# A change to a kernel

A Trainium2 kernel in raw Bass for eight cores. Each change is traced through the code before it is run; then its result is given, and at the end why.

## The inputs

From the reference program:

~~~python
kernel_name = 'mk_recurrent_d1_jaxref_1024_3e0338'
def setup_inputs(seed: int = 0):
    np.random.seed(seed)
    _w = jnp.asarray
    def _L0_attn_setup():
        import jax, jax.numpy as jnp
        import numpy as np
        B, S, D = (8, 2048, 1024)
        key = jax.random.key(seed)
        k1, k2, k3, k4 = jax.random.split(key, 4)
        return {'hidden_states': jax.random.normal(k1, (B, S, D), dtype=jnp.float32), 'w_dec_attn': jax.random.normal(k2, (D, D), dtype=jnp.float32), 'w_out': jax.random.normal(k3, (D, 2 * D), dtype=jnp.float32) * 0.02, 'b_out': jnp.zeros((D,), dtype=jnp.float32)}
    _L0_attn_in = _L0_attn_setup()
    def _L0_ffn_setup():
        import jax, jax.numpy as jnp
        import numpy as np
        HIDDEN = 1024
        INTER = 4096
        N_EXPERTS = 8
        TOP_K = 2
        INIT_STD = 0.02
        key = jax.random.key(seed)
        ks = jax.random.split(key, 6)
        x = jax.random.normal(ks[0], (2, 1024, HIDDEN), dtype=jnp.float32)
        Wg = jax.random.normal(ks[1], (N_EXPERTS, HIDDEN), dtype=jnp.float32) * INIT_STD
        W1 = jax.random.normal(ks[2], (N_EXPERTS, HIDDEN, INTER), dtype=jnp.float32) * INIT_STD
        b1 = jnp.zeros((N_EXPERTS, INTER), dtype=jnp.float32)
        W2 = jax.random.normal(ks[3], (N_EXPERTS, INTER, HIDDEN), dtype=jnp.float32) * INIT_STD
        b2 = jnp.zeros((N_EXPERTS, HIDDEN), dtype=jnp.float32)
        return {'x': x, 'Wg': Wg, 'W1': W1, 'b1': b1, 'W2': W2, 'b2': b2}
    _L0_ffn_in = _L0_ffn_setup()
    _d = {
        "L0_attn_hidden_states": _L0_attn_in["hidden_states"],
        "L0_attn_w_dec_attn": _L0_attn_in["w_dec_attn"],
        "L0_attn_w_out": _L0_attn_in["w_out"],
        "L0_attn_b_out": _L0_attn_in["b_out"],
        "L0_ffn_Wg": _L0_ffn_in["Wg"],
        "L0_ffn_W1": _L0_ffn_in["W1"],
        "L0_ffn_b1": _L0_ffn_in["b1"],
        "L0_ffn_W2": _L0_ffn_in["W2"],
        "L0_ffn_b2": _L0_ffn_in["b2"],
    }
    _x0 = _d["L0_attn_hidden_states"]
    _d["L0_attn_hidden_states"] = jax.random.normal(jax.random.fold_in(jax.random.key(seed), 1), (2, 8192, 1024), dtype=_x0.dtype)
    del _x0
    return _d
~~~

## The kernel

This version passes the check below. Parts that the changes do not touch are left out, as marked.

~~~python
from contextlib import ExitStack
import numpy as np
import ml_dtypes
import concourse.bass as bass
import concourse.mybir as mybir
from concourse.bass_utils import run_bass_kernel_spmd
F32 = mybir.dt.float32
BF16 = mybir.dt.bfloat16
I32 = mybir.dt.int32
U8 = mybir.dt.uint8
AF = mybir.ActivationFunctionType
ALU = mybir.AluOpType
AX = mybir.AxisListType
D = 1024
NE = 8
S = 8192
TQ = 2048
NQT = 16
NEG = -3.0e38
KB = 1024
NB = 24
WID = [128 if b % 3 == 1 else 256 for b in range(NB)]
TILE0 = [sum(WID[:b]) // 128 for b in range(NB + 1)]
NTILE = TILE0[NB]
NSLOT = NTILE * 128
NPC = 32
NWROW = NE * 16 * 128
UNITS = [(c2, qt) for c2 in range(8) for qt in range(2 * c2, NQT)]
NU = len(UNITS)
PAIR_U0 = [min(u for u in range(NU) if UNITS[u][0] == c) for c in range(8)] + [NU]
def n_chunks(u):
    c2, qt = UNITS[u]
    return 1 if qt == 2 * c2 else 2
def is_last(u):
    c2, qt = UNITS[u]
    return qt // 2 == c2
def _plan():
    order, unit = [(c, j) for c in range(2) for j in (1, 2, 3)], [-1] * 6
    of7 = [(c, j) for c in (14, 15) for j in (1, 2, 3)]
    for p in range(7):
        u0, n = PAIR_U0[p], 16 - 2 * p
        if p < 6:
            order += [(c, j) for c in (2 * p + 2, 2 * p + 3) for j in (1, 2, 3)]
            unit += [u0 + i * (n - 2) // 6 for i in range(6)]
        if p >= 4:
            order += of7[2 * (p - 4):2 * (p - 4) + 2]
            unit += [u0 + (n - 2 if p < 6 else 0) + i for i in range(2)]
    return order, unit
ORDER, BEGIN = _plan()
NFIRST = NQT + 6
NXT = NQT + len(ORDER)
READY = [NQT + 1 + max(i for i, (c, _) in enumerate(ORDER) if c // 2 == p) for p in range(8)]
def key_tiles(u):
    return [NQT + i for i, at in enumerate(BEGIN) if at == u]
def build_nc():
    nc = bass.Bass("TRN2", target_bir_lowering=False)
    def din(name, shape, dt=F32):
        return nc.dram_tensor(name, shape, dt, kind="ExternalInput").ap()
    def scratch(name, shape, dt=BF16):
        return nc.dram_tensor(name, shape, dt, kind="Internal").ap()
    d_xq, d_xk = din("xq", [TQ, D]), din("xk", [S - TQ, D])
    d_mask = din("masks", [2, 128, 512], BF16)
    d_wdec, d_wout = din("w_dec", [8, 128, D]), din("w_out", [16, 128, D])
    d_bout, d_wg = din("b_out", [1, D]), din("WgT", [128, 64])
    d_w1, d_w2 = din("W1r", [NWROW + 128, 2048]), din("W2r", [NWROW + 128, 2048])
# ... lines 66 to 69 left out
    d_y = nc.dram_tensor("y", [TQ, D], F32, kind="ExternalOutput").ap()
    d_xs, d_os = scratch("x_sorted", [NSLOT, D]), scratch("o_sorted", [NSLOT, D])
    d_xT, d_xn = scratch("xT_own", [128, NQT * D]), scratch("xn_own", [128, NQT * D])
    d_ctx = scratch("ctx_own", [TQ, D])
    with ExitStack() as stack:
        e = stack.enter_context
        def sem(name):
            return e(nc.semaphore(name))
        rA = e(nc.sbuf_tensor("rA", [128, 32 * KB], U8))
        rB = e(nc.sbuf_tensor("rB", [128, 32 * KB], U8))
        rC = e(nc.sbuf_tensor("rC", [128, 64 * KB], U8))
        rD = e(nc.sbuf_tensor("rD", [128, 64 * KB], U8))
        idb = e(nc.sbuf_tensor("idb", [128, 128], BF16))
        cb = e(nc.sbuf_tensor("cb", [128, 256], BF16))
        cf = e(nc.sbuf_tensor("cf", [128, 64], F32))
        masks = e(nc.sbuf_tensor("masks_sb", [128, 1024], BF16))
        wgT = e(nc.sbuf_tensor("wgT", [128, 64], BF16))
        stats = e(nc.sbuf_tensor("stats", [128, 64], F32))
        nm = e(nc.sbuf_tensor("nm", [128, 128], F32))
        alpha = e(nc.sbuf_tensor("alpha", [128, 128], F32))
        rsum = e(nc.sbuf_tensor("rsum", [128, 128], F32))
        lsum = e(nc.sbuf_tensor("lsum", [128, 32], F32))
        pbuf = e(nc.sbuf_tensor("pbuf", [128, 2 * 1024], BF16))
        ptb = e(nc.sbuf_tensor("ptb", [128, 1024], BF16))
        cnb = e(nc.sbuf_tensor("cnb", [128, 1024], BF16))
        slot1 = e(nc.sbuf_tensor("slot1", [128, 16], I32))
        slot2 = e(nc.sbuf_tensor("slot2", [128, 16], I32))
        widx = e(nc.sbuf_tensor("widx", [128, NB * 16], I32))
        zero = cnb
        gw = e(nc.sbuf_tensor("gw", [128, 32], F32))
        b1s = e(nc.sbuf_tensor("b1s", [128, 96], F32))
        gate_b = e(nc.sbuf_tensor("gate_b", [128, 128], BF16))
        def part(r, lo, size, dt):
            return r[:, lo:lo + size].bitcast(dt)
        xT = part(rA, 0, 32 * KB, BF16)
        q_fm = part(rB, 0, 32 * KB, BF16)
        ctx = part(rC, 0, 64 * KB, F32)
        wdec = part(rC, 16 * KB, 16 * KB, BF16)
        xn_tm = part(rC, 32 * KB, 32 * KB, BF16)
        h_sb = [part(rC, 0, 16 * KB, BF16), part(rB, 0, 16 * KB, BF16)]
        wout = [part(rB, (16 + i * 2) * KB, 2 * KB, BF16) for i in range(8)]
        wout += [part(rC, i * 2 * KB, 2 * KB, BF16) for i in range(8)]
        xg = [part(rA, 12 * KB, 4 * KB, BF16), part(rC, 44 * KB, 4 * KB, BF16)]
        ost = [part(rC, 20 * KB + i * 2 * KB, 2 * KB, BF16) for i in range(4)]
        c_at = [(rD, c % 4 * 16 * KB) for c in range(14)] + [(rC, 0), (rC, 16 * KB)]
        kfm = [part(r, lo, 8 * KB, BF16) for r, lo in c_at]
        ktm = [part(r, lo + 8 * KB, 8 * KB, BF16) for r, lo in c_at]
        xst = [part(rD, (32 + i * 4) * KB, 4 * KB, F32) for i in range(4)]
        xst += [part(rC, i * 4 * KB, 4 * KB, F32) for i in range(4)]
        xst += [part(rA, i * 4 * KB, 4 * KB, F32) for i in range(3)]
        ring = [part(rA, (16 + i * 4) * KB, 4 * KB, BF16) for i in range(4)]
        ring += [part(rC, (32 + i * 4) * KB, 4 * KB, BF16) for i in range(3)]
        ring += [part(rD, (32 + i * 4) * KB, 4 * KB, BF16) for i in range(8)]
        ring += [part(rD, i * 4 * KB, 4 * KB, BF16) for i in range(8)]
        ring += [part(rA, i * 4 * KB, 4 * KB, BF16) for i in range(3)]
        ring += [part(rC, 16 * KB, 4 * KB, BF16), part(rC, 28 * KB, 4 * KB, BF16)]
        ring += [part(rC, (48 + i * 4) * KB, 4 * KB, BF16) for i in range(4)]
# ... lines 127 to 130 left out
        f_ctx = [part(rD, (56 + i * 2) * KB, 2 * KB, BF16) for i in range(4)]
        f_cT = [part(rA, (16 + i * 2) * KB, 2 * KB, BF16) for i in range(2)]
        f_gT = part(rA, 20 * KB, 4 * KB, BF16)
        f_b2, f_bo = part(rA, 24 * KB, 2 * KB, BF16), part(rA, 26 * KB, 2 * KB, BF16)
        f_th = [part(rC, (32 + i * 2) * KB, 2 * KB, BF16) for i in range(2)]
        f_sg = [part(rC, (36 + i * 2) * KB, 2 * KB, BF16) for i in range(2)]
# ... lines 137 to 145 left out
        rst, tie, thr1, thr2 = cf_r[:, 0:128], cf_r[:, 128:256], cf_r[:, 256:272], cf_r[:, 272:280]
        pairs_of, place40, count24 = cf_r[:, 280:312], cf_r[:, 312:352], cf_r[:, 352:376]
        own24, first8 = cf_r[:, 376:400], cf_r[:, 400:408]
        def xs_at(i):
            return (i % 8, i // 8 + 1) if i < NFIRST else (8 + (i - NFIRST) % 3, (i - NFIRST) // 3 + 1)
        psS = e(nc.psum_tensor("psS", [128, 2048], F32))
        psX = e(nc.psum_tensor("psX", [128, 1024], F32))
        psT = e(nc.psum_tensor("psT", [128, 1024], BF16))
        psK = e(nc.psum_tensor("psK", [128, 1024], BF16))
        TK = [psT, psK]
        HB = [psT[:, :].bitcast(F32), psK[:, :].bitcast(F32)]
        psO = [psS[:, 0:1024], psS[:, 1024:2048], psX[:, :]]
        l_c, l_k, l_wg = sem("l_c"), sem("l_k"), sem("l_wg")
        l_wdec = [sem("l_wdec0"), sem("l_wdec1")]
        l_x = [sem(f"l_x{i}") for i in range(11)]
        l_own = [sem("l_own0"), sem("l_own1")]
        l_w = [sem(f"l_w{i}") for i in range(NPC)]
        l_xg, l_b1 = [sem("l_xg0"), sem("l_xg1")], sem("l_b1")
        l_wo, l_fc = sem("l_wo"), sem("l_fc")
        l_f = [sem(f"l_f{i}") for i in range(4)]
        l_fx, l_o = [sem(f"l_fx{i}") for i in range(4)], [sem(f"l_o{i}") for i in range(4)]
        o_fill, o_sc, o_xT, o_xn, o_ctx = (sem(n) for n in ("o_fill", "o_sc", "o_xT", "o_xn", "o_ctx"))
        o_os = [sem(f"o_os{i}") for i in range(4)]
        o_y = [sem(f"o_y{i}") for i in range(4)]
        t_xT, t_q, t_lg, t_rt, t_gT = (sem(n) for n in ("t_xT", "t_q", "t_lg", "t_rt", "t_gT"))
        t_s, t_p, t_pv = sem("t_s"), sem("t_p"), sem("t_pv")
        t_h, t_w, t_o = sem("t_h"), sem("t_w"), sem("t_o")
        t_cT, t_out, t_yb = sem("t_cT"), sem("t_out"), sem("t_yb")
        v_step, v_zero, v_var, v_xT = sem("v_step"), sem("v_zero"), sem("v_var"), sem("v_xT")
        v_mask, v_gd, v_cnt, v_gT, v_slot, v_widx = (
            sem(n) for n in ("v_mask", "v_gd", "v_cnt", "v_gT", "v_slot", "v_widx"))
        v_nm, v_cx, v_cn, v_b1 = sem("v_nm"), sem("v_cx"), sem("v_cn"), sem("v_b1")
        v_o, v_cT, v_y, v_out = sem("v_o"), sem("v_cT"), sem("v_y"), sem("v_out")
        a_step, a_xn, a_q, a_ge = sem("a_step"), sem("a_xn"), sem("a_q"), sem("a_ge")
        a_e, a_p, a_h, a_ta, a_si = sem("a_e"), sem("a_p"), sem("a_h"), sem("a_ta"), sem("a_si")
        block = e(nc.Block())
        @block.sync
        def _(sp):
            def load_x(i):
                sl, turn = xs_at(i)
                if turn > 1:
                    sp.wait_ge(a_xn, i - 7 if i < NFIRST else i - 2)
                src = d_xq[i * 128:(i + 1) * 128, :] if i < 16 else d_xk[(3 * ORDER[i - 16][0] + ORDER[i - 16][1] - 1) * 128:
                                                                         (3 * ORDER[i - 16][0] + ORDER[i - 16][1]) * 128, :]
                sp.dma_start(out=xst[sl], in_=src).then_inc(l_x[sl], 16)
            load_x(0)
            sp.dma_start(out=cf[:, :], in_=d_cf[:, 0:64]).then_inc(l_c, 16)
            sp.dma_start(out=idb[:, :], in_=d_idb).then_inc(l_c, 16)
            for i in range(1, 4):
                load_x(i)
# ... lines 196 to 202 left out
            for i in range(16, NFIRST):
                load_x(i)
            sp.wait_ge(v_xT, 2)
            for c in range(2):
                sp.dma_start(out=ktm[c][:, 0:1024], in_=xn_tm[:, c * 1024:(c + 1) * 1024]).then_inc(l_own[0], 16)
                sp.dma_start(out=kfm[c][:, 0:1024], in_=xT[:, c * 1024:(c + 1) * 1024]).then_inc(l_own[0], 16)
            sp.wait_ge(v_xT, 8)
            sp.dma_start(out=d_xT[:, 0:8192], in_=xT[:, 0:8192]).then_inc(o_xT, 16)
            sp.wait_ge(t_q, 16)
            sp.wait_ge(t_lg, 8)
            sp.wait_ge(o_xT, 16)
            sp.wait_ge(l_own[0], 64)
            for i in key_tiles(0) + key_tiles(1):
                load_x(i)
            sp.wait_ge(a_xn, 16)
            sp.dma_start(out=d_xn, in_=xn_tm).then_inc(o_xn, 16)
            sp.wait_ge(v_xT, 16)
            sp.dma_start(out=d_xT[:, 8192:16384], in_=xT[:, 8192:16384]).then_inc(o_xT, 16)
            def load_own(p):
                for c in (2 * p, 2 * p + 1):
                    sp.dma_start(out=ktm[c][:, 0:1024], in_=d_xn[:, c * 1024:(c + 1) * 1024]).then_inc(l_own[p % 2], 16)
                    sp.dma_start(out=kfm[c][:, 0:1024], in_=d_xT[:, c * 1024:(c + 1) * 1024]).then_inc(l_own[p % 2], 16)
            def load_xg(b):
                if b >= 2:
                    sp.wait_ge(t_h, 32 * (b - 1))
                sp.dma_start_transpose(out=xg[b % 2][:, 0:8 * WID[b]].rearrange("p (c n) -> p c n", c=8),
                                       in_=d_xs[TILE0[b] * 128:TILE0[b + 1] * 128, :]).then_inc(l_xg[b % 2], 16)
            for u in range(NU):
                if u + 2 < NU:
                    for i in key_tiles(u + 2):
                        load_x(i)
                if u == 4:
                    sp.wait_ge(a_xn, NFIRST)
                    sp.wait_ge(v_widx, 1)
                    sp.wait_ge(o_xn, 16)
                    sp.wait_ge(o_xT, 2 * 16)
                    load_own(1)
                for p in range(2, 7):
                    if u == PAIR_U0[p - 1] + 1:
                        sp.wait_ge(t_pv, PAIR_U0[p - 1])
                        load_own(p)
                if u == PAIR_U0[5] + 2:
                    sp.wait_ge(v_cn, 8)
                    sp.wait_ge(l_own[1], 3 * 64)
                    load_own(7)
                if u == 16:
                    sp.wait_ge(o_sc, 32 * 16)
                    sp.wait_ge(t_q, 32)
                    sp.wait_ge(t_lg, 16)
                    load_xg(0)
                    sp.dma_start(out=b1all, in_=d_b1).then_inc(l_b1, 16)
                if u == PAIR_U0[5] + 3:
                    sp.wait_ge(v_cn, 12)
                    load_xg(1)
                if is_last(u):
                    qt = UNITS[u][1]
                    sp.wait_ge(v_cn, qt + 1)
                    sp.dma_start(out=d_ctx[qt * 128:(qt + 1) * 128, :], in_=cnb[:, :]).then_inc(o_ctx, 16)
            def load_f(qt):
                sl = qt % 4
                sp.dma_start(out=f_xT[sl], in_=d_xT[:, qt * 1024:(qt + 1) * 1024]).then_inc(l_f[sl], 16)
                sp.dma_start(out=f_ctx[sl], in_=d_ctx[qt * 128:(qt + 1) * 128, :]).then_inc(l_f[sl], 16)
            def load_fx(qt):
                sp.dma_start(out=f_x[qt % 4], in_=d_xq[qt * 128:(qt + 1) * 128, :]).then_inc(l_fx[qt % 4], 16)
            for b in range(NB):
                if b + 2 < NB:
                    load_xg(b + 2)
                if b == NB - 1:
                    sp.wait_ge(t_h, NB * 32)
                    sp.wait_ge(o_ctx, NQT * 16)
                    for qt in range(4):
                        load_f(qt)
                    for qt in range(4):
                        load_fx(qt)
                for n in range(TILE0[b], TILE0[b + 1]):
                    sp.wait_ge(v_o, n + 1)
                    sp.dma_start(out=d_os[n * 128:(n + 1) * 128, :], in_=ost[n % 4]).then_inc(o_os[n % 4], 16)
            for qt in range(NQT):
                sl = qt % 4
                if qt >= 1 and qt + 3 < NQT:
                    sp.wait_ge(o_y[(qt - 1) % 4], 16 * ((qt - 1) // 4 + 1))
                    load_fx(qt + 3)
                if qt + 4 < NQT:
                    sp.wait_ge(t_out, qt + 1)
                    load_f(qt + 4)
# ... lines 288 to 292 left out
        def _(g):
            last_slot, last_w = g.to_reg(NSLOT - 1), g.to_reg(NWROW - 1)
            g.dma_start(out=wgT[:, :], in_=d_wg).then_inc(l_wg, 16)
            g.wait_ge(l_x[1], 16)
            for fc in range(8):
                g.dma_start(out=wdec[:, fc * 1024:(fc + 1) * 1024], in_=d_wdec[fc]).then_inc(l_wdec[fc // 4], 16)
            g.wait_ge(l_x[xs_at(NFIRST - 1)[0]], 16 * xs_at(NFIRST - 1)[1])
            g.wait_ge(v_zero, 1)
            nr = NSLOT // 128
            xs3 = d_xs.rearrange("(p r) d -> p r d", p=128)
            for i in range(6):
                lo, hi = nr * i // 6, nr * (i + 1) // 6
# ... lines 305 to 307 left out
            g.wait_ge(o_fill, 6 * 16)
            for tt in range(NQT):
                for sl in (slot1, slot2):
                    g.indirect_dma_start(
                        out=d_xs, out_offset=bass.IndirectOffsetOnAxis(ap=sl[:, tt:tt + 1], axis=0),
                        in_=xn_tm[:, tt * 1024:(tt + 1) * 1024], in_offset=None,
                        bounds_check=last_slot).then_inc(o_sc, 16)
            g.wait_ge(v_widx, 1)
            g.wait_ge(t_q, 32)
            g.wait_ge(t_lg, 16)
            g.wait_ge(o_xT, 2 * 16)
            def fetch(b, k):
                j = b * 16 + k % 16
                g.indirect_dma_start(
                    out=ring[k], out_offset=None, in_=d_w1 if k < 16 else d_w2,
                    in_offset=bass.IndirectOffsetOnAxis(ap=widx[:, j:j + 1], axis=0),
                    bounds_check=last_w, oob_is_err=False).then_inc(l_w[k], 16)
            for k in range(NPC):
                if k == 4:
                    g.wait_ge(v_cn, 12)
                elif k == 7:
                    g.wait_ge(t_pv, PAIR_U0[6])
                elif k == 15:
                    g.wait_ge(t_pv, PAIR_U0[7])
                elif k == 23:
                    g.wait_ge(a_xn, NXT)
                elif k == 26:
                    g.wait_ge(t_pv, NU)
                elif k == 28:
                    g.wait_ge(v_cn, NQT)
                fetch(0, k)
            for b in range(NB):
                if b == 2:
                    g.wait_ge(t_s, NU)
                    for fc in range(8):
                        g.dma_start(out=wout[fc], in_=d_wout[fc]).then_inc(l_wo, 16)
                for k in range(16):
                    if b + 1 < NB:
                        g.wait_ge(t_h, b * 32 + 2 * k + 2)
                        fetch(b + 1, k)
                    if b:
                        g.wait_ge(t_w, (b - 1) * 16 + k + 1)
                        fetch(b, 16 + k)
            g.wait_ge(t_h, NB * 32)
            g.wait_ge(t_w, (NB - 1) * 16)
            g.dma_start(out=f_b2[0:8, :], in_=d_b2).then_inc(l_fc, 16)
            g.dma_start(out=f_bo[0:1, :], in_=d_bout).then_inc(l_fc, 16)
            for fc in range(8, 16):
                g.dma_start(out=wout[fc], in_=d_wout[fc]).then_inc(l_wo, 16)
            g.wait_ge(t_w, NB * 16)
            for i in range(4):
                g.wait_ge(o_os[i], 16 * (NTILE // 4))
            for qt in range(NQT):
                if qt >= 4:
                    g.wait_ge(v_y, 2 * (qt - 3))
# ... lines 363 to 368 left out
        def _(t):
            def turn(i):
                t.wait_ge(a_xn, i + 1)
                if i < NFIRST:
                    bank = TK[i % 2]
                    if i >= 2:
                        t.wait_ge(v_xT, i - 1)
                else:
                    bank = psK
                    t.wait_ge(v_xT, i)
                if i < 16:
                    src = xn_tm[:, i * 1024:(i + 1) * 1024]
                else:
                    c, j = ORDER[i - 16]
                    src = ktm[c][:, j * 1024:(j + 1) * 1024]
                for fc in range(8):
                    x = t.transpose(bank[:, fc * 128:(fc + 1) * 128], src[:, fc * 128:(fc + 1) * 128], idb[:, :])
                x.then_inc(t_xT, 1)
# ... lines 387 to 389 left out
            for half in range(2):
                t.wait_ge(l_wdec[half], 4 * 16)
            for n in range(32):
                ts, fcp = divmod(n, 8)
                if fcp == 0:
                    t.wait_ge(v_xT, 4 * ts + 4)
                if n >= 4:
                    t.wait_ge(a_q, n - 3)
# ... lines 398 to 405 left out
                elif n < 16:
                    if n == 12:
                        t.wait_ge(l_wg, 16)
                    for qt in range(4 * (n - 12), 4 * (n - 12) + 4):
                        t.wait_ge(v_xT, qt + 1)
                        for fc in range(8):
                            x = t.matmul(psX[:, qt * 8:(qt + 1) * 8],
# ... lines 413 to 425 left out
            def scores(u, c):
                c2, qt = UNITS[u]
                if c >= n_chunks(u):
                    return
                if c == 0:
                    t.wait_ge(v_xT, READY[c2])
                    t.wait_ge(l_own[c2 % 2], 64 * (c2 // 2 + 1))
                    if u >= 2:
                        t.wait_ge(a_e, u - 1)
                keys = kfm[2 * c2 + c].rearrange("p (t c n) -> p t c n", t=4, c=8)
                for fc in range(8):
                    x = t.matmul(psS[:, (u % 2) * 1024 + c * 512:(u % 2) * 1024 + (c + 1) * 512],
                                 q_fm[:, fc * 2048 + qt * 128: fc * 2048 + (qt + 1) * 128],
                                 keys[:, :, fc, :], start=(fc == 0), stop=(fc == 7))
                if c == n_chunks(u) - 1:
                    x.then_inc(t_s, 1)
            def turn_p(u):
                t.wait_ge(a_e, u + 1)
                if u:
                    t.wait_ge(a_p, u)
                for k in range(4 * n_chunks(u)):
                    x = t.transpose(psT[:, k * 128:(k + 1) * 128],
                                    pbuf[:, (u % 2) * 1024 + k * 128:(u % 2) * 1024 + (k + 1) * 128], idb[:, :])
                x.then_inc(t_p, 1)
            def pv(u):
                c2, qt = UNITS[u]
                nk = 4 * n_chunks(u)
                t.wait_ge(a_p, u + 1)
                if u:
                    t.wait_ge(v_cx, u)
                else:
                    t.wait_ge(v_cnt, 1)
                for k in range(nk):
                    for dh in range(2):
                        x = t.matmul(psX[:, dh * 512:(dh + 1) * 512], ptb[:, k * 128:(k + 1) * 128],
                                     ktm[2 * c2 + k // 4][:, (k % 4) * 1024 + dh * 512:
                                                          (k % 4) * 1024 + (dh + 1) * 512],
                                     start=(k == 0), stop=(k == nk - 1))
                x.then_inc(t_pv, 1)
            t.wait_ge(a_q, 32)
            scores(0, 0)
            scores(0, 1)
            for u in range(NU):
                new = key_tiles(u - 1) if u else []
                if u + 1 < NU:
                    scores(u + 1, 0)
                turn_p(u)
                if u + 1 < NU:
                    scores(u + 1, 1)
                for i in new[0:1]:
                    turn(i)
                pv(u)
                for i in new[1:]:
                    turn(i)
            def first(b, ich):
                wid, k = WID[b], ich // 2
                if ich == 0:
                    t.wait_ge(l_xg[b % 2], 16 * (b // 2 + 1))
                if ich % 2 == 0:
                    t.wait_ge(l_w[k], 16 * (b + 1))
                m = b * 32 + ich
                if m >= 2:
                    t.wait_ge(a_h, m - 1)
                elif m == 0:
                    t.wait_ge(a_p, NU)
                    t.wait_ge(v_xT, NXT)
                for fc in range(8):
                    x = t.matmul(HB[ich % 2][:, 0:wid],
                                 ring[k][:, fc * 256 + (ich % 2) * 128: fc * 256 + (ich % 2 + 1) * 128],
                                 xg[b % 2][:, fc * wid:(fc + 1) * wid], start=(fc == 0), stop=(fc == 7))
                x.then_inc(t_h, 1)
            def second(b, ich):
                wid, ntt, n = WID[b], WID[b] // 128, 16 + ich // 2
                if ich % 2 == 0:
                    t.wait_ge(l_w[n], 16 * (b + 1))
                t.wait_ge(a_h, b * 32 + ich + 1)
                for k in range(ntt):
                    tile = TILE0[b] + k
                    if ich == 0:
                        if tile >= 3:
                            t.wait_ge(v_o, tile - 2)
                        else:
                            t.wait_ge(v_cx, NU)
                    for dh in range(2):
                        x = t.matmul(psO[tile % 3][:, dh * 512:(dh + 1) * 512],
                                     h_sb[b % 2][:, ich * wid + k * 128: ich * wid + (k + 1) * 128],
                                     ring[n][:, (ich % 2) * 1024 + dh * 512:(ich % 2) * 1024 + (dh + 1) * 512],
                                     start=(ich == 0), stop=(ich == 31))
                    if ich == 31 and k < ntt - 1:
                        x.then_inc(t_o, 1)
                if ich % 2 == 1:
                    x.then_inc(t_w, 1)
            for ich in range(32):
                first(0, ich)
            for b in range(NB):
                for i in range(34):
                    if b == NB - 1 and i == 4:
                        t.wait_ge(a_h, NB * 32)
                        for qt in range(NQT):
                            x = t.transpose(TK[qt // 8][0:8, qt % 8 * 128:(qt % 8 + 1) * 128],
                                            gate_b[:, qt * 8:(qt + 1) * 8], idb[:, :])
                            if qt % 8 == 7:
                                x.then_inc(t_gT, 1)
                    if b + 1 < NB and i < 32:
                        first(b + 1, i)
                    if i >= 2:
                        second(b, i - 2)
            def turn_c(qt):
                sl = qt % 2
                t.wait_ge(l_f[qt % 4], 32 * (qt // 4 + 1))
                if qt >= 2:
                    t.wait_ge(v_cT, qt - 1)
                else:
                    t.wait_ge(v_gT, qt + 1)
                for fc in range(8):
                    x = t.transpose(TK[sl][:, fc * 128:(fc + 1) * 128], f_ctx[qt % 4][:, fc * 128:(fc + 1) * 128],
                                    idb[:, :])
                x.then_inc(t_cT, 1)
            turn_c(0)
            t.wait_ge(l_wo, 16 * 16)
            t.wait_ge(l_fc, 2 * 16)
            t.wait_ge(v_o, NTILE)
            for qt in range(NQT):
                sl = qt % 2
                if qt >= 2:
                    t.wait_ge(a_ta, qt - 1)
                if qt + 1 < NQT:
                    turn_c(qt + 1)
                if qt:
# ... lines 555 to 558 left out
                x.then_inc(t_yb, 1)
                for src in range(2):
                    if src:
                        t.wait_ge(v_cT, qt + 1)
                    lhs = f_cT[sl] if src else f_xT[qt % 4]
                    for fc in range(8):
                        for dh in range(2):
                            t.matmul(psS[:, sl * 1024 + dh * 512: sl * 1024 + (dh + 1) * 512],
# ... lines 567 to 574 left out
        def _(v):
            steps = [0]
            def step(inst):
                inst.then_inc(v_step, 1)
                steps[0] += 1
                v.wait_ge(v_step, steps[0])
            def stat(i):
                so = (i % 4) * 16
                sl, turn = xs_at(i)
                v.wait_ge(l_x[sl], 16 * turn)
                if i >= 4:
                    v.wait_ge(a_xn, i - 3)
                step(v.bn_stats(stats[:, so:so + 6], xst[xs_at(i)[0]][:, 0:512]))
                step(v.bn_stats(stats[:, so + 6:so + 12], xst[xs_at(i)[0]][:, 512:1024]))
                step(v.bn_aggr(stats[:, so + 12:so + 14], stats[:, so:so + 12]))
                v.tensor_tensor(stats[:, so + 12:so + 14], stats[:, so + 12:so + 14], mp1, ALU.mult).then_inc(v_var, 1)
            def evac(i):
                v.wait_ge(t_xT, i + 1)
                bank = TK[i % 2] if i < NFIRST else psK
                if i < 16:
                    v.tensor_copy(xT[:, i * 1024:(i + 1) * 1024], bank[:, :]).then_inc(v_xT, 1)
                else:
                    c, j = ORDER[i - 16]
                    v.tensor_copy(kfm[c][:, j * 1024:(j + 1) * 1024], bank[:, :]).then_inc(v_xT, 1)
            v.memset(zero[:, :], 0.0).then_inc(v_zero, 1)
            step(v.memset(alpha[:, :], 0.0))
# ... lines 601 to 605 left out
            def arr(k):
                return rt[:, k * 128:(k + 1) * 128]
            def te(a):
                return a.rearrange("p (t e) -> p t e", e=8)
            def by_t(a):
                return a.unsqueeze(2).to_broadcast([128, 16, 8])
# ... lines 612 to 627 left out
            step(v.tensor_copy(L, psX[:, 0:128]))
            def choose(src, m, r, oh):
                step(v.reduce_max(m, te(src), axis=AX.X))
                step(v.tensor_tensor(te(eq), te(src), by_t(m), ALU.is_ge))
                step(v.tensor_tensor(eq, eq, tie, ALU.mult))
                step(v.reduce_max(r, te(eq), axis=AX.X))
                step(v.tensor_tensor(te(oh), te(eq), by_t(r), ALU.is_equal))
# ... lines 635 to 658 left out
            def grid(n, m):
                return big[:, 0:n * m].rearrange("p (n m) -> p n m", m=m)
            def rows_of(a, n, m):
                return a.unsqueeze(2).to_broadcast([128, n, m])
            def cols_of(a, n, m):
                return a.unsqueeze(1).to_broadcast([128, n, m])
# ... lines 665 to 711 left out
            def tables():
# ... lines 713 to 728 left out
                step(v.scalar_tensor_tensor(w5, ebf2.unsqueeze(2).to_broadcast([128, NB, 16]), 2048.0,
                                            pidx.unsqueeze(1).to_broadcast([128, NB, 16]), ALU.mult, ALU.add))
                v.tensor_scalar_min(widx[:, :], wide[:, 0:16 * NB], cf[:, 4:5]).then_inc(v_widx, 1)
            def softmax(u):
                c2, qt = UNITS[u]
                k = qt * 8 + c2
                sc = psS[:, (u % 2) * 1024:(u % 2) * 1024 + 512 * n_chunks(u)]
                v.wait_ge(t_s, u + 1)
                if is_last(u):
                    dg = sc[:, 512 * (n_chunks(u) - 1):512 * n_chunks(u)]
                    step(v.tensor_tensor(dg, dg, masks[:, 0:512] if qt == 0 else masks[:, 512:1024], ALU.add))
                mx = lsum[:, 16 + u % 2:17 + u % 2]
                step(v.reduce_max(mx, sc, axis=AX.X))
                if c2 == 0:
                    v.tensor_scalar_mul(nm[:, k:k + 1], mx, -1.0).then_inc(v_nm, 1)
                else:
                    v.scalar_tensor_tensor(nm[:, k:k + 1], mx, -1.0, nm[:, k - 1:k], ALU.mult, ALU.min).then_inc(v_nm, 1)
            def rescale(u):
                c2, qt = UNITS[u]
                k = qt * 8 + c2
                c_t = ctx[:, qt * 1024:(qt + 1) * 1024]
                v.wait_ge(t_pv, u + 1)
                if c2 == 0:
                    if qt == 0:
                        v.wait_ge(a_xn, NFIRST)
                    elif qt == 4:
                        v.wait_ge(t_q, 32)
                    elif qt == 8:
                        v.wait_ge(o_sc, 32 * 16)
                        v.wait_ge(o_xn, 16)
                        v.wait_ge(l_own[0], 64)
                    v.tensor_copy(c_t, psX[:, :]).then_inc(v_cx, 1)
                else:
                    v.scalar_tensor_tensor(c_t, c_t, alpha[:, k:k + 1], psX[:, :], ALU.mult, ALU.add).then_inc(v_cx, 1)
                if is_last(u):
                    step(v.tensor_tensor_scan(lsum[:, 0:c2 + 1], alpha[:, qt * 8:k + 1], rsum[:, qt * 8:k + 1], 0.0,
                                              ALU.mult, ALU.add))
                    step(v.reciprocal(lsum[:, 8:9], lsum[:, c2:c2 + 1]))
                    v.wait_ge(v_cx, u + 1)
                    if qt:
                        v.wait_ge(o_ctx, 16 * qt)
                    else:
                        v.wait_ge(o_fill, 6 * 16)
                    v.tensor_scalar_mul(cnb[:, :], c_t, lsum[:, 8:9]).then_inc(v_cn, 1)
            v.wait_ge(l_k, 4 * 16)
            softmax(0)
            for u in range(NU):
                new = key_tiles(u - 1) if u else []
                if u + 1 < NU:
                    softmax(u + 1)
                if u == 0:
                    tables()
                for i in key_tiles(u):
                    stat(i)
                for i in new[0:1]:
                    evac(i)
                rescale(u)
                for i in new[1:]:
                    evac(i)
            def b1_of(b):
                hot = stats[:, 0:8]
                step(v.tensor_scalar(hot, iota8, ebf[:, b:b + 1], None, ALU.is_equal))
                step(v.tensor_tensor(b1tmp.rearrange("p (i e) -> p i e", e=8), b1all.rearrange("p (i e) -> p i e", e=8),
                                     hot.unsqueeze(1).to_broadcast([128, 32, 8]), ALU.mult))
                if b >= 3:
                    v.wait_ge(a_h, 32 * (b - 2))
                v.reduce_sum(b1s[:, (b % 3) * 32:(b % 3 + 1) * 32], b1tmp.rearrange("p (i e) -> p i e", e=8),
                             axis=AX.X).then_inc(v_b1, 1)
                v.wait_ge(v_b1, b + 1)
            v.wait_ge(l_b1, 16)
            v.wait_ge(t_p, NU)
            b1_of(0)
            b1_of(1)
            for b in range(NB):
                if b + 2 < NB:
                    b1_of(b + 2)
                if b == NB - 1:
                    for half in range(2):
                        v.wait_ge(t_gT, half + 1)
                        v.tensor_copy(f_gT[0:8, half * 1024:(half + 1) * 1024], TK[half][0:8, :]).then_inc(v_gT, 1)
                for k in range(WID[b] // 128):
                    n = TILE0[b] + k
                    if WID[b] == 256 and k == 0:
                        v.wait_ge(t_o, TILE0[b] - b + 1)
                    else:
                        v.wait_ge(t_w, (b + 1) * 16)
                    if n >= 4:
                        v.wait_ge(o_os[n % 4], 16 * (n // 4))
                    v.tensor_copy(ost[n % 4], psO[n % 3]).then_inc(v_o, 1)
            def evac_c(qt):
                sl = qt % 2
                v.wait_ge(t_cT, qt + 1)
                if qt >= 2:
                    v.wait_ge(t_out, qt - 1)
                v.tensor_copy(f_cT[sl], TK[sl][:, :]).then_inc(v_cT, 1)
            evac_c(0)
            for qt in range(NQT):
                sl, sf = qt % 2, qt % 4
                if qt + 1 < NQT:
                    evac_c(qt + 1)
                v.wait_ge(t_yb, qt + 1)
# ... lines 830 to 842 left out
        def _(s):
            steps = [0]
            def step(inst):
                inst.then_inc(a_step, 1)
                steps[0] += 1
                s.wait_ge(a_step, steps[0])
            def norm(i):
# ... lines 850 to 857 left out
                else:
# ... lines 859 to 862 left out
                    elif 4 <= c < 14:
                        s.wait_ge(t_pv, PAIR_U0[c // 2 - 1])
                    elif c >= 14:
                        s.wait_ge(v_cn, 8)
                s.activation(dst, xst[xs_at(i)[0]], AF.Identity, scale=var, bias=nb).then_inc(a_xn, 1)
            s.wait_ge(l_c, 2 * 16)
            for i in range(5):
# ... lines 870 to 880 left out
            def softmax(u):
                c2, qt = UNITS[u]
                k = qt * 8 + c2
                w = 512 * n_chunks(u)
                s.wait_ge(v_nm, u + 1)
                if c2:
                    s.activation(alpha[:, k:k + 1], nm[:, k - 1:k], AF.Exp, scale=-1.0, bias=nm[:, k:k + 1])
                if u >= 2:
                    s.wait_ge(t_p, u - 1)
                s.activation(pbuf[:, (u % 2) * 1024:(u % 2) * 1024 + w], psS[:, (u % 2) * 1024:(u % 2) * 1024 + w],
                             AF.Exp, bias=nm[:, k:k + 1], accum_out=rsum[:, k:k + 1]).then_inc(a_e, 1)
            def copy_p(u):
                w = 512 * n_chunks(u)
                s.wait_ge(t_p, u + 1)
                if u:
                    s.wait_ge(t_pv, u)
                s.copy(ptb[:, 0:w], psT[:, 0:w]).then_inc(a_p, 1)
            softmax(0)
            for u in range(NU):
# ... lines 900 to 904 left out
            for b in range(NB):
                s.wait_ge(v_b1, b + 1)
                if b == 0:
                    s.wait_ge(t_pv, NU)
                elif b == 1:
                    s.wait_ge(t_s, NU)
                else:
                    s.wait_ge(t_w, (b - 1) * 16)
                for ich in range(32):
                    s.wait_ge(t_h, b * 32 + ich + 1)
                    s.activation(h_sb[b % 2][:, ich * WID[b]:(ich + 1) * WID[b]], HB[ich % 2][:, 0:WID[b]], AF.Gelu,
                                 bias=b1s[:, (b % 3) * 32 + ich:(b % 3) * 32 + ich + 1]).then_inc(a_h, 1)
            s.wait_ge(t_w, NB * 16)
            for qt in range(NQT):
                sl = qt % 2
# ... lines 920 to 927 left out
    def arr(name):
        return np.ascontiguousarray(np.asarray(inputs[name]), dtype=np.float32)
    def rows(w):
        out = np.zeros((NWROW + 128, 2048), dtype=np.float32)
        out[:NWROW] = w.reshape(NWROW, 2048)
        return out
# ... lines 934 to 968 left out
    for core in range(8):
# ... lines 970 to 982 left out
def kernel(**inputs):
    if "full" not in _nc_cache:
        _nc_cache["full"] = build_nc()
    nc = _nc_cache["full"]
    in_maps = _host_inputs(inputs)
    res = run_bass_kernel_spmd(nc, in_maps, core_ids=list(range(8)))
    out = np.empty((2, S, D), dtype=np.float32)
    for core in range(8):
        s, m = core // 4, core % 4
        out[s].reshape(16, 4, 128, D)[:, m] = res.results[core]["y"].reshape(16, 128, D)
    return out
~~~

## The check

Each version is built for the chip and then run in the instruction-level simulator with its race detector on. The run must end, and the outputs must be finite and agree with the reference within bounds. A version can fail by a data race, a semaphore race, a deadlock, NaN or inf, wrong values, a read of memory that it has not written, or a refusal by the build. The simulator fills memory that was never written with NaN and refuses most reads of bytes that still belong to an earlier tile.

## Change 1, to the kernel above

~~~diff
--- before.py
+++ after.py
@@ -50,6 +50,8 @@
 NFIRST = NQT + 6
 NXT = NQT + len(ORDER)
 READY = [NQT + 1 + max(i for i, (c, _) in enumerate(ORDER) if c // 2 == p) for p in range(8)]
+X_UNITS = [40, 41]
+DONE = {u: NQT + sum(1 for at in BEGIN if at < u) for u in X_UNITS}
 def key_tiles(u):
     return [NQT + i for i, at in enumerate(BEGIN) if at == u]
 def build_nc():
@@ -110,6 +112,8 @@
         wout = [part(rB, (16 + i * 2) * KB, 2 * KB, BF16) for i in range(8)]
         wout += [part(rC, i * 2 * KB, 2 * KB, BF16) for i in range(8)]
         xg = [part(rA, 12 * KB, 4 * KB, BF16), part(rC, 44 * KB, 4 * KB, BF16)]
+        xr0 = [part(rA, (28 + i * 2) * KB, 2 * KB, BF16) for i in range(2)]
+        xr = [ptb[:, :], cnb[:, :]]
         ost = [part(rC, 20 * KB + i * 2 * KB, 2 * KB, BF16) for i in range(4)]
         c_at = [(rD, c % 4 * 16 * KB) for c in range(14)] + [(rC, 0), (rC, 16 * KB)]
         kfm = [part(r, lo, 8 * KB, BF16) for r, lo in c_at]
@@ -155,12 +159,15 @@
         TK = [psT, psK]
         HB = [psT[:, :].bitcast(F32), psK[:, :].bitcast(F32)]
         psO = [psS[:, 0:1024], psS[:, 1024:2048], psX[:, :]]
+        def x_bank(b):
+            return psO[TILE0[b - 1] % 3 if b > 1 else 2][:, 0:512].bitcast(BF16)
         l_c, l_k, l_wg = sem("l_c"), sem("l_k"), sem("l_wg")
         l_wdec = [sem("l_wdec0"), sem("l_wdec1")]
         l_x = [sem(f"l_x{i}") for i in range(11)]
         l_own = [sem("l_own0"), sem("l_own1")]
         l_w = [sem(f"l_w{i}") for i in range(NPC)]
-        l_xg, l_b1 = [sem("l_xg0"), sem("l_xg1")], sem("l_b1")
+        l_xr, l_b1 = [sem("l_xr0"), sem("l_xr1")], sem("l_b1")
+        t_xg, v_xg = sem("t_xg"), sem("v_xg")
         l_wo, l_fc = sem("l_wo"), sem("l_fc")
         l_f = [sem(f"l_f{i}") for i in range(4)]
         l_fx, l_o = [sem(f"l_fx{i}") for i in range(4)], [sem(f"l_o{i}") for i in range(4)]
@@ -222,11 +229,11 @@
                 for c in (2 * p, 2 * p + 1):
                     sp.dma_start(out=ktm[c][:, 0:1024], in_=d_xn[:, c * 1024:(c + 1) * 1024]).then_inc(l_own[p % 2], 16)
                     sp.dma_start(out=kfm[c][:, 0:1024], in_=d_xT[:, c * 1024:(c + 1) * 1024]).then_inc(l_own[p % 2], 16)
-            def load_xg(b):
-                if b >= 2:
-                    sp.wait_ge(t_h, 32 * (b - 1))
-                sp.dma_start_transpose(out=xg[b % 2][:, 0:8 * WID[b]].rearrange("p (c n) -> p c n", c=8),
-                                       in_=d_xs[TILE0[b] * 128:TILE0[b + 1] * 128, :]).then_inc(l_xg[b % 2], 16)
+            def load_xr(n):
+                sl = n % 2
+                if n >= 4:
+                    sp.wait_ge(t_xg, n - 1)
+                sp.dma_start(out=xr[sl], in_=d_xs[n * 128:(n + 1) * 128, :]).then_inc(l_xr[sl], 16)
             for u in range(NU):
                 if u + 2 < NU:
                     for i in key_tiles(u + 2):
@@ -249,11 +256,9 @@
                     sp.wait_ge(o_sc, 32 * 16)
                     sp.wait_ge(t_q, 32)
                     sp.wait_ge(t_lg, 16)
-                    load_xg(0)
+                    for k in range(2):
+                        sp.dma_start(out=xr0[k], in_=d_xs[k * 128:(k + 1) * 128, :]).then_inc(l_xr[k], 16)
                     sp.dma_start(out=b1all, in_=d_b1).then_inc(l_b1, 16)
-                if u == PAIR_U0[5] + 3:
-                    sp.wait_ge(v_cn, 12)
-                    load_xg(1)
                 if is_last(u):
                     qt = UNITS[u][1]
                     sp.wait_ge(v_cn, qt + 1)
@@ -264,9 +269,13 @@
                 sp.dma_start(out=f_ctx[sl], in_=d_ctx[qt * 128:(qt + 1) * 128, :]).then_inc(l_f[sl], 16)
             def load_fx(qt):
                 sp.dma_start(out=f_x[qt % 4], in_=d_xq[qt * 128:(qt + 1) * 128, :]).then_inc(l_fx[qt % 4], 16)
+            sp.wait_ge(t_pv, NU)
+            sp.wait_ge(o_ctx, NQT * 16)
+            load_xr(2)
             for b in range(NB):
                 if b + 2 < NB:
-                    load_xg(b + 2)
+                    for n in range(TILE0[b + 2], TILE0[b + 3]):
+                        load_xr(n)
                 if b == NB - 1:
                     sp.wait_ge(t_h, NB * 32)
                     sp.wait_ge(o_ctx, NQT * 16)
@@ -323,7 +332,9 @@
                     in_offset=bass.IndirectOffsetOnAxis(ap=widx[:, j:j + 1], axis=0),
                     bounds_check=last_w, oob_is_err=False).then_inc(l_w[k], 16)
             for k in range(NPC):
-                if k == 4:
+                if k == 3:
+                    g.wait_ge(t_xg, 2)
+                elif k == 4:
                     g.wait_ge(v_cn, 12)
                 elif k == 7:
                     g.wait_ge(t_pv, PAIR_U0[6])
@@ -462,11 +473,30 @@
                                                           (k % 4) * 1024 + (dh + 1) * 512],
                                      start=(k == 0), stop=(k == nk - 1))
                 x.then_inc(t_pv, 1)
+            def turn_x(b, k):
+                n = TILE0[b] + k
+                if b == 0:
+                    src = xr0[k]
+                    t.wait_ge(l_xr[k], 16)
+                else:
+                    src = xr[n % 2]
+                    t.wait_ge(l_xr[n % 2], 16 * (n // 2 + 1))
+                    t.wait_ge(v_xg, n)
+                    if b < 3:
+                        t.wait_ge(v_cx, NU)
+                    else:
+                        t.wait_ge(v_o, TILE0[b - 1] - 2)
+                bank = psK if b == 0 else x_bank(b)
+                for fc in range(8):
+                    x = t.transpose(bank[:, fc * 128:(fc + 1) * 128], src[:, fc * 128:(fc + 1) * 128], idb[:, :])
+                x.then_inc(t_xg, 1)
             t.wait_ge(a_q, 32)
             scores(0, 0)
             scores(0, 1)
             for u in range(NU):
                 new = key_tiles(u - 1) if u else []
+                if u - 1 in X_UNITS:
+                    t.wait_ge(v_xg, X_UNITS.index(u - 1) + 1)
                 if u + 1 < NU:
                     scores(u + 1, 0)
                 turn_p(u)
@@ -477,10 +507,13 @@
                 pv(u)
                 for i in new[1:]:
                     turn(i)
+                if u in X_UNITS:
+                    t.wait_ge(v_xT, DONE[u])
+                    turn_x(0, X_UNITS.index(u))
             def first(b, ich):
                 wid, k = WID[b], ich // 2
                 if ich == 0:
-                    t.wait_ge(l_xg[b % 2], 16 * (b // 2 + 1))
+                    t.wait_ge(v_xg, TILE0[b + 1])
                 if ich % 2 == 0:
                     t.wait_ge(l_w[k], 16 * (b + 1))
                 m = b * 32 + ich
@@ -517,6 +550,8 @@
                     x.then_inc(t_w, 1)
             for ich in range(32):
                 first(0, ich)
+                if ich == 16:
+                    turn_x(1, 0)
             for b in range(NB):
                 for i in range(34):
                     if b == NB - 1 and i == 4:
@@ -528,6 +563,8 @@
                                 x.then_inc(t_gT, 1)
                     if b + 1 < NB and i < 32:
                         first(b + 1, i)
+                    if b + 2 < NB and i in (8, 20) and (i - 8) // 12 < WID[b + 2] // 128:
+                        turn_x(b + 2, (i - 8) // 12)
                     if i >= 2:
                         second(b, i - 2)
             def turn_c(qt):
@@ -770,6 +807,14 @@
                     else:
                         v.wait_ge(o_fill, 6 * 16)
                     v.tensor_scalar_mul(cnb[:, :], c_t, lsum[:, 8:9]).then_inc(v_cn, 1)
+            def evac_x(b, k):
+                n = TILE0[b] + k
+                dst = xg[b % 2][:, 0:8 * WID[b]].rearrange("p (c n) -> p c n", c=8)[:, :, k * 128:(k + 1) * 128]
+                v.wait_ge(t_xg, n + 1)
+                if b >= 2 and k == 0:
+                    v.wait_ge(t_h, 32 * (b - 1))
+                bank = psK if b == 0 else x_bank(b)
+                v.tensor_copy(dst, bank[:, :].rearrange("p (c n) -> p c n", c=8)).then_inc(v_xg, 1)
             v.wait_ge(l_k, 4 * 16)
             softmax(0)
             for u in range(NU):
@@ -785,6 +830,8 @@
                 rescale(u)
                 for i in new[1:]:
                     evac(i)
+                if u in X_UNITS:
+                    evac_x(0, X_UNITS.index(u))
             def b1_of(b):
                 hot = stats[:, 0:8]
                 step(v.tensor_scalar(hot, iota8, ebf[:, b:b + 1], None, ALU.is_equal))
@@ -799,9 +846,12 @@
             v.wait_ge(t_p, NU)
             b1_of(0)
             b1_of(1)
+            evac_x(1, 0)
             for b in range(NB):
                 if b + 2 < NB:
                     b1_of(b + 2)
+                    for k in range(WID[b + 2] // 128):
+                        evac_x(b + 2, k)
                 if b == NB - 1:
                     for half in range(2):
                         v.wait_ge(t_gT, half + 1)
~~~

### Trace

1. Hunks in order.
- Constants: `X_UNITS = [40, 41]`, `DONE`.
- Buffers: `xr0` at rA 28 to 32 KB, `xr = [ptb, cnb]`.
- `x_bank(b)`, a bf16 view of 512 fp32 columns of one `psO` entry. Semaphores `l_xr[2]`, `t_xg`, `v_xg` replace `l_xg[2]`.
- sync: `load_xr` replaces `load_xg`. `xr0` loads go at u == 16, the u == 63 load and its `v_cn` 12 wait go away, and `load_xr(2)` follows `t_pv` NU and `o_ctx`.
- gpsimd: `t_xg` 2 before `fetch(0, 3)`.
- tensor: `turn_x` at units 40 and 41, at ich 16 of `first(0)`, and at i = 8 and 20 of each b; `first` waits on `v_xg`.
- vector: `evac_x` at the matching places.

2. Numbers. `PAIR_U0` = 0, 16, 30, 42, 52, 60, 66, 70, 72 and NU = 72. `WID` = 256, 128, 256, 256, 128, 256, ... so `TILE0` = 0, 2, 3, 5, 7, 8, 10, 12, 13, ... and NTILE = 40. `BEGIN` has six -1, then 0, 2, 4, 7, 9, 11; 16 to 26 by twos; 30, 31, 33, 35, 36, 38; 42, 43, ... `DONE[40]` = 16 + 24 = 40, and `DONE[41]` is 40 too.

3. Is psK free at `turn_x(0, 0)`? Key tile 39 (begin 38) is turned in iteration 39; nothing begins at 39, 40 or 41. `t.wait_ge(v_xT, DONE[u])` asks for 40 evacuations, tiles 0 to 39, and the vector engine does the last in its iteration 39. Tile 40 turns in iteration 43, after the waits on `v_xg` 1 (u = 41) and 2 (u = 42). So neither the second transpose nor `turn(40)` overwrites an unread psK.

4. Could those waits lock? At u = 41 tensor stops before `scores(42, 0)`. The vector engine in iteration 40 needs `softmax(41)` (scores issued in tensor's iteration 40), `rescale(40)` (`t_pv` 41, already issued), then `evac_x(0, 0)` on `t_xg` 1. None needs scores 42. In iteration 41 `softmax(42)` wants `t_s` 43, which tensor gives after `v_xg` 1. `scores(42)` wants `READY[3]` = 16 + 1 + 23 = 40, already met.

5. `xr0` bytes. rA 28 to 32 KB held xT and becomes `ring[3]`. The load follows `o_sc`, `t_q` 32 and `t_lg` 16, and sync passed `o_xT` 32 and `v_widx` at u == 4. Those cover what gpsimd waits for before its own ring fetches into rA. `fetch(0, 3)` now waits `t_xg` 2, so both transposes have read `xr0`. Gpsimd stalls there until unit 41; its next wait, `v_cn` 12, comes only at unit 61, and no engine wants ring data sooner. `b1all`'s place is on a left-out line, but it outlives `fetch(0, 3)`, so it cannot lie in `ring[3]`.

6. `xr` bytes. ptb is last read by `pv(71)`; `sp.wait_ge(t_pv, NU)` covers it. cnb is last read by the sixteenth ctx store; `sp.wait_ge(o_ctx, NQT * 16)` covers it. Does anything live through the FFN sit there? `copy_p` and the `v_cn` writes overwrite both through attention, so `ebf`, `iota8` and `b1all` cannot. `b1tmp` is first written right after a wait on `t_p` NU, the count that frees pbuf, so it likely lies there and not in ptb.

7. Counts of `l_xr`. Slot 0 receives tile 0 (16), 2 (32), 4 (48); slot 1 tile 1 (16), 3 (32). The wait `16 * (n // 2 + 1)` gives 32 for n = 2, 32 for n = 3, 48 for n = 4. The Trainium skill warns that two DMAs in flight on one semaphore can satisfy a count early. `load_xr(n)` waits `t_xg >= n - 1`, so tile n - 2 is already transposed, hence its load was awaited. For n = 2 and 3 the `t_pv` NU wait follows both `xr0` uses. One load per semaphore is in flight.

8. Transpose order must be tile order, since `t_xg` and `v_xg` are plain counts. Tensor: 0, 1 (units), 2 (ich 16), then b = 0 gives 3 (i = 8) and 4 (i = 20), b = 1 gives 5, 6, b = 2 gives 7 only, as `(20 - 8) // 12 = 1` is not below 1. Vector follows the same order. Matches.

9. `x_bank`. b = 1 and b = 2 use `psO[2]`; both wait `v_cx` NU, and tile 3 also waits `v_xg` 3, so tile 2 is out. Tile 2's sum opens on `psO[2]` in `second(1, 0)`, iteration 1, after `first(2, 0)` has waited `v_xg` 5.
For b = 3: bank `psO[TILE0[2] % 3]` = `psO[0]`, last held by output tile 0, with `v_o` >= 3 - 2 = 1. During iteration 1 only tile 2 in `psO[2]` accumulates. Tile 3 opens `psO[0]` in iteration 2 at i = 2, after `first(3, 0)` waited `v_xg` 7.
Middle, b = 6: bank 10 % 3 = 1 wait: the index is `TILE0[5]` = 8, bank 2, wait `v_o` 6, so tile 5 is evacuated. Iteration 4 accumulates tile 7 in bank 1.
Last, b = 23: made in iteration 21, read out before `first(23, 0)` in iteration 22. In general the wait names tile `TILE0[b-1] - 3`, which belongs to a batch before the current one. So no open accumulation shares the bank, and vector reads a bank that tensor is not writing.

10. Does the FFN loop lock? Vector iteration b: `b1_of(b+2)`, `evac_x(b+2, ...)`, then output copies of b. `evac_x` needs tensor i = 8 and 20 of iteration b; `turn_x` needs `v_o` at most `TILE0[b]`, from vector iteration b - 1. `t_h` 32(b+1) was reached in tensor iteration b - 1. `second(b, 0)` needs `v_o` at most `TILE0[b] - 1`, also from iteration b - 1. Output copies need the end of `second(b)` and, from tile 4 on, the store of tile n - 4, which belongs to batch b - 2 or earlier. Sync iteration b loads tiles of b + 2 on counts tensor reached in iteration b - 1, then stores. Before the loop, `evac_x(1, 0)` needs ich 16 of `first(0)`, which needs `v_b1` 1, already given. No cycle.

11. `xg` writes. `xg[0]`, rA 12 to 16 KB, is written at unit 40: xT readers are ordered through `l_xr` from sync's waits. `xg[1]`, rC 44 to 48 KB, was ctx of qt 11; the removed `v_cn` 12 wait is covered because vector itself waited `o_ctx` 240 at qt 15 before `evac_x(1, 0)`. Reuse of a slot waits `t_h >= 32 * (b - 1)`, and `first(b, 0)` waits `v_xg >= TILE0[b + 1]`.

12. Layout and legality. Block fc puts feature fc*128 + p at partition p, token along columns; the copy places it at [c, k*128 + n]. That is the xT arrangement already used with fc-blocked weights; the weight host layout is left out. Output and input are both bf16, 1024 bf16 = 2 KB, one bank, unit step. The Trainium skill states that a 2-byte PE transpose lands correctly with even aligned runs and overwrites; later `start=True` matmuls clear bits anyway. Vector reads bf16 PSUM into strided SBUF, which is legal. Semaphores total about 123 of the 256 on the core, of which some are reserved.

13. Weighing. Step 9 contains a muddled first bank figure that the same sentence replaces by bank 2. No fault is found. The riskiest access is the transpose into `x_bank(b)` between two output tiles, closed by `t.wait_ge(v_o, TILE0[b - 1] - 2)` before and `t.wait_ge(v_xg, TILE0[b + 1])` after. The remaining doubt is in left-out lines and the F32-to-BF16 view. The forecast is a pass.

Verdict before the run: it passes the check (chance of passing: 85 in 100).

### Result

The version passed the check.

## Why change 1 passed

A near version failed with a data race:

~~~text
PsumBankConflict: PSUM bank conflict (core 0): Activation READ(psK) and the earlier PE WRITE(psK) both use PSUM bank 7, partitions 0-31, and nothing orders them: the earlier instruction is PE instruction #3778 and engine Activation is only synchronized with PE instructions through #3762.
Prior Instruction I-6668 :  PE Matmult out=[dt.bfloat16@psK_set+896:[[1024, 128], [1, 128]]] in=[dt.bfloat16@idb_set:[[128, 128], [1, 128]], dt.bfloat16@ptb_set+896:[[1024, 128], [1, 128]]] start_tensor_calc=True stop_tensor_calc=True is_transpose=True tile_size=(128, 128) tile_position=(0, 0)  update:S[t_xg]++1
[cut]
~~~

From that version to this one:

~~~diff
--- before.py
+++ after.py
@@ -160,4 +160,6 @@
         HB = [psT[:, :].bitcast(F32), psK[:, :].bitcast(F32)]
         psO = [psS[:, 0:1024], psS[:, 1024:2048], psX[:, :]]
+        def x_bank(b):
+            return psO[TILE0[b - 1] % 3 if b > 1 else 2][:, 0:512].bitcast(BF16)
         l_c, l_k, l_wg = sem("l_c"), sem("l_k"), sem("l_wg")
         l_wdec = [sem("l_wdec0"), sem("l_wdec1")]
@@ -481,12 +483,11 @@
                     t.wait_ge(l_xr[n % 2], 16 * (n // 2 + 1))
                     t.wait_ge(v_xg, n)
-                    if n == 2:
-                        t.wait_ge(a_p, NU)
+                    if b < 3:
+                        t.wait_ge(v_cx, NU)
+                    else:
+                        t.wait_ge(v_o, TILE0[b - 1] - 2)
+                bank = psK if b == 0 else x_bank(b)
                 for fc in range(8):
-                    if b == 0:
-                        to = psK[:, fc * 128:(fc + 1) * 128]
-                    else:
-                        to = TK[fc // 4][:, (4 + fc % 4) * 128:(5 + fc % 4) * 128]
-                    x = t.transpose(to, src[:, fc * 128:(fc + 1) * 128], idb[:, :])
+                    x = t.transpose(bank[:, fc * 128:(fc + 1) * 128], src[:, fc * 128:(fc + 1) * 128], idb[:, :])
                 x.then_inc(t_xg, 1)
             t.wait_ge(a_q, 32)
@@ -811,13 +812,8 @@
                 dst = xg[b % 2][:, 0:8 * WID[b]].rearrange("p (c n) -> p c n", c=8)[:, :, k * 128:(k + 1) * 128]
                 v.wait_ge(t_xg, n + 1)
-                if b == 0:
-                    v.tensor_copy(dst, psK[:, :].rearrange("p (c n) -> p c n", c=8)).then_inc(v_xg, 1)
-                else:
-                    if b >= 2 and k == 0:
-                        v.wait_ge(t_h, 32 * (b - 1))
-                    for half in range(2):
-                        x = v.tensor_copy(dst[:, half * 4:half * 4 + 4, :],
-                                          TK[half][:, 512:1024].rearrange("p (c n) -> p c n", c=4))
-                    x.then_inc(v_xg, 1)
+                if b >= 2 and k == 0:
+                    v.wait_ge(t_h, 32 * (b - 1))
+                bank = psK if b == 0 else x_bank(b)
+                v.tensor_copy(dst, bank[:, :].rearrange("p (c n) -> p c n", c=8)).then_inc(v_xg, 1)
             v.wait_ge(l_k, 4 * 16)
             softmax(0)
~~~

The easiest place to break was the PSUM bank given to the transposes that now run inside the FFN loop. `HB` gives the scalar engine's Gelu the banks of psT and psK, and within a batch each Gelu waits only on `t_h`; the other waits come once, at the batch's start.

The near version put each later tile into `TK[fc // 4][:, (4 + fc % 4) * 128:(5 + fc % 4) * 128]`, the upper half of those same banks. Its message pairs an Activation READ(psK) with a PE transpose into `psK_set+896`, sourced from `ptb_set+896` and carrying `t_xg`. Nothing orders that Gelu and that transpose: the `t_h` counts that this Gelu has waited for all come before `t_xg`, and `turn_x` does not wait on `a_h`. Disjoint columns do not help: the message names bank 7, partitions 0-31, and the Trainium skill says two engines must be kept apart by bank and quadrant, not by address.

In the passing version `bank = psK if b == 0 else x_bank(b)` moves later tiles into `psO` banks, which in the FFN only the tensor and vector engines use. `t.wait_ge(v_o, TILE0[b - 1] - 2)` (or `t.wait_ge(v_cx, NU)` for b below 3) waits for the last occupant's evacuation, and `t.wait_ge(v_xg, TILE0[b + 1])` in `first` comes before the next sum opens there. psK for b = 0 is used at units 40 and 41, and both copies precede the FFN through `v_xg`.

The trace in hindsight. The forecast was right. Step 9 decided it: it named the last occupant of each `x_bank` and the waits before and after, and recounting b = 3 (bank 0, `v_o` 1) and b = 6 (bank 2, `v_o` 6) agrees. Steps 3 and 4 likewise hold for psK at units 40 and 41. The trace never set the scalar engine's reads of `HB` beside the new writes; the near version shows that this was the live risk, although choosing `psO` closes it. The pass settles, for the simulator, the doubt of step 13 about the F32-to-BF16 view. Steps 5 and 6 reasoned about `b1all` and `b1tmp`, whose places are on left-out lines; the pass fits them. Behaviour on a chip was not run.

To carry over. When a change adds PE transposes into PSUM beside a running pipeline, list every engine that touches the chosen bank, whatever columns it uses, and find the semaphore wait that orders each one against the new write.
